# A change to a kernel

A Trainium2 kernel in raw Bass. Each change is traced through the code before it is run; then its result is given, and at the end why.

## The inputs

From the reference program:

~~~python
kernel_name = 'mk_adj_preln_d1_adj_r2_e80e70'
~~~

The reference program's inputs, by name, type and shape:

~~~text
x: float32 [2048, 256]
adj: int32 [2048, 2048]
nodemask: int32 [2048]
L0_gnn_h_target: float32 [2048, 256]
L0_gnn_ln1_scale: float32 [256]
L0_gnn_ln1_bias: float32 [256]
L0_gnn_Wq: float32 [256, 256]
L0_gnn_bq: float32 [256]
L0_gnn_Wk: float32 [256, 256]
L0_gnn_bk: float32 [256]
L0_gnn_Wv: float32 [256, 256]
L0_gnn_bv: float32 [256]
L0_gnn_Wo: float32 [256, 256]
L0_gnn_bo: float32 [256]
L0_gnn_ln2_scale: float32 [256]
L0_gnn_ln2_bias: float32 [256]
L0_gnn_W1: float32 [256, 1024]
L0_gnn_W2: float32 [1024, 256]
~~~

## The kernel

This version passes the check below. Parts that the changes do not touch are left out, as marked.

~~~python
from contextlib import ExitStack
import concourse.bass as bass
from concourse import mybir
ALU = mybir.AluOpType
ACT = mybir.ActivationFunctionType
AX = mybir.AxisListType
F32 = mybir.dt.float32
F32R = mybir.dt.float32r
I32 = mybir.dt.int32
P = 128
N = 2048
D = 256
H = 8
HD = D // H
F = 4 * D
EPS = 1e-5
NEG = 1e30
HUGE = 3e38
QSCALE = -float(HD) ** -0.5
NB = N // P
DC = D // P
FC = F // P
GT = 512
GB = GT // P
NG = N // GT
HG = P // HD
PAIR = 2 * P
NPAIR = N // PAIR
CH = 1024
UCH = 2 * N // CH
PCH = UCH * H
PAIRS_IN_BODY = 2
BCH = PAIRS_IN_BODY * PCH
BU = PAIRS_IN_BODY * H
TRIPS = NPAIR // PAIRS_IN_BODY
ROWS = UCH // 2
FULLS = 8
HALF = P // 2
TURNS = FULLS // 2
TBLOCKS = NB * ROWS // TURNS
VECTOR_FULLS = (0, 3, 4)
SCALAR_FULLS = (1, 2, 5, 6, 7)
PV_LAG = 2
SUM_LAG = PV_LAG + HG
DEN_STEP = 3
TURN_STEP = 5
PR = 4
PLACE = (0, 1, 3, 2)
MR = 16
CR = HG + 1
FR = 4
POOL_LOW = (1, 3)
VECTOR_LOW = tuple(f for f in range(FC) if f not in POOL_LOW)
def program(nc, x, adj, nodemask, h_target, ln1_scale, ln1_bias, Wq, bq, Wk, bk, Wv, bv, Wo, bo,
            ln2_scale, ln2_bias, W1, W2, out):
    with ExitStack() as ctx:
        def sb(name, shape, dt=F32):
            return ctx.enter_context(nc.sbuf_tensor(name, shape, dt))
        def sem(name):
            return ctx.enter_context(nc.semaphore(name))
        parts_scr = nc.dram_tensor("parts_scr", (2, D, N), F32).ap()
        bias_scr = nc.dram_tensor("bias_scr", (D,), F32).ap()
        ctx_scr = nc.dram_tensor("ctx_scr", (D, N), F32).ap()
        rden_scr = nc.dram_tensor("rden_scr", (NB, H, P), F32).ap()
        kst = sb("kst", [P, H, N], F32R)
        qst = sb("qst", [P, 2, H, PAIR], F32R)
        vals = sb("vals", [P, NB, D])
        prob = sb("prob", [P, PR, N])
        probT = sb("probT", [P, 2, NB, PAIR])
        mask = sb("mask", [P, 2, 2, N])
        cpart = sb("cpart", [P, CR, PAIR])
        csum = sb("csum", [P, PAIR])
        cin0 = sb("cin0", [P, DC, GT])
        cin1 = sb("cin1", [P, DC, GT])
        cin2 = sb("cin2", [P, DC, GT])
        htin = sb("htin", [P, GB, D])
        s1_row = sb("s1_row", [P, D])
        mv_t = sb("mv_t", [P, 2 * NG, GB, 2])
        rstd_t = sb("rstd_t", [P, 2 * NG, GB])
        wo = sb("wo", [P, DC, D])
        rows2 = sb("rows2", [P, 3, D])
        ident = sb("ident", [P, P])
        part_sel = sb("part_sel", [P, HD])
        minhalf = sb("minhalf", [P, MR])
        minrow = sb("minrow", [P, MR // 2])
        denrow = sb("denrow", [P, 2, 2, H])
        rden = sb("rden", [P, NB, H])
        rdenT = sb("rdenT", [2 * H, P])
        half_neg = sb("half_neg", [P, GB])
        nmask_i = wo[0:NB, 0, 0:P].bitcast(I32)
        nmask_r = wo[0:NB, 0, P:2 * P]
        bias_r = wo[0:5 * DC, 1, 0:P]
        bias_c = sb("bias_c", [P, 3 * DC])
        nmaskf = sb("nmaskf", [P, NB])
        kbias = sb("kbias", [P, DC])
        qbias_s = sb("qbias_s", [P, DC])
        stats = sb("stats", [P, GB, 6])
        mv = sb("mv", [P, 2, GB, 2])
        vareps = sb("vareps", [P, 2, GB])
        rstd = sb("rstd", [P, 2, GB])
        xs = [prob[:, 0:2, :].rearrange("p a (b d) -> p (a b) d", d=D), probT[:, 0, :, :]]
        turned_ring = prob[:, 2, :].rearrange("p (r c n) -> p r c n", r=2, c=DC)
        mask_i = prob[:, 3, :].bitcast(I32)
        spare = probT[:, 1, :, :].rearrange("p b t -> p (b t)")
        wqkv = spare[:, 0:3 * DC * D].rearrange("p (w c n) -> p w c n", w=3, c=DC)
        ofs = 3 * DC * D
        wo_early = spare[:, ofs:ofs + DC * D].rearrange("p (c n) -> p c n", c=DC)
        ofs += DC * D
        brow = spare[0:1, ofs:ofs + 3 * D].rearrange("p (r n) -> p r n", r=3)
        ofs += 3 * D
        small_f = spare[:, ofs:NB * PAIR]
        rest_bm = [htin[:, 0:2, :].rearrange("p b d -> p (b d)"), cin0[:, 0, :], cin0[:, 1, :],
                   cpart[:, 0:2, :].rearrange("p r t -> p (r t)")]
        bias_m = [[prob[:, 3, g * GT:(g + 1) * GT] for g in range(NG)], rest_bm]
        ring_hl = mask[:, 1, :, :].rearrange("p a n -> p (a n)").bitcast(F32R).rearrange(
            "p (r s n) -> p r s n", r=FR, s=2)
        kring = qst[:, :, :, :].rearrange("p b h t -> p (b h t)").rearrange("p (r s n) -> p r s n", r=FR, s=2)
        NS = 2 * NG
        stats_x = small_f[:, 0:6 * GB].rearrange("p (b s) -> p b s", s=6)
        stats_h = small_f[:, 6 * GB:12 * GB].rearrange("p (b s) -> p b s", s=6)
        ofs = 12 * GB
        mv_x = small_f[:, ofs:ofs + NS * GB * 2].rearrange("p (k b s) -> p k b s", k=NS, s=2)
        ofs += 2 * NS * GB
        eps_x, var_h, root_h, mean_r, nbias_h, nmean_x = (
            small_f[:, ofs + a * NS * GB:ofs + (a + 1) * NS * GB].rearrange("p (k b) -> p k b", k=NS)
            for a in range(6))
        mv_h, rstd_h = mv_t[:, :, :, :], rstd_t[:, :, :]
        w12 = mask[:, 0, :, :]
        k1 = kst[:, :, :].rearrange("p h n -> p (h n)")
        q1 = qst[:, :, :, :].rearrange("p b h t -> p b (h t)")
        w1h = q1[:, 0, :]
        w1l, w2h, w2l = (kst[:, h, :] for h in range(3))
        W1L_HEAD, W2H_HEAD, W2L_HEAD, HID_HEAD = range(4)
        NORM_PIECES = 2 * DC
        hidTh, hidTl = (k1[:, 3 * N + s * DC * GT:3 * N + (s + 1) * DC * GT].rearrange("p (c n) -> p c n", c=DC)
                        for s in range(2))
        gelh, gell = (k1[:, 4 * N + s * FC * GT:4 * N + (s + 1) * FC * GT].rearrange("p (c n) -> p c n", c=FC)
                      for s in range(2))
        rsps = [hid_place.bitcast(F32) for hid_place in (hidTh, hidTl, hidTh)]
        w1h_c, w1l_c = (w.rearrange("p (c f) -> p c f", c=DC) for w in (w1h, w1l))
        w2h_c, w2l_c = (w.rearrange("p (c d) -> p c d", c=FC) for w in (w2h, w2l))
        gel = prob[:, 0:2, :].rearrange("p a (c n) -> p (a c) n", n=GT)
        cin_rest = probT[:, :, :, :].rearrange("p b s t -> p (b s t)")[:, 0:DC * GT].rearrange(
            "p (c n) -> p c n", c=DC)
        cins = [cin0[:], cin1[:], cin2[:], cin_rest]
        rsps.append(probT[:, :, :, :].rearrange("p b s t -> p (b s t)")[:, DC * GT:2 * DC * GT].rearrange(
            "p (c n) -> p c n", c=DC))
        m1 = mask[:, 1, :, :].rearrange("p a n -> p (a n)")
        s2_bc, b2_bc, bo_bc = (rows2[:, k, :] for k in range(3))
        hid = m1[:, 1024:2048].rearrange("p (b d) -> p b d", d=D)
        xres = m1[:, 3072:4096].rearrange("p (b d) -> p b d", d=D)
        ht2 = vals[:, 0:2 * GB, :]
        score = [ctx.enter_context(nc.psum_tensor(f"score{i}", [P, CH], F32)) for i in range(2)]
        trA = ctx.enter_context(nc.psum_tensor("trA", [P, GT], F32))
        trB = ctx.enter_context(nc.psum_tensor("trB", [P, GT], F32))
        pv = ctx.enter_context(nc.psum_tensor("pv", [P, GT], F32))
        trC = ctx.enter_context(nc.psum_tensor("trC", [P, GT], F32))
        places = ((trA, trB), (pv, trC))
        bank = [score[0][:, 0:GT], score[0][:, GT:CH], score[1][:, 0:GT], score[1][:, GT:CH],
                trA[:, :], trB[:, :], pv[:, :], trC[:, :]]
        s_rows = sem("mask_and_biases_loaded")
        s_w1 = sem("ln1_scale_loaded")
        s_wq = sem("query_weights_loaded")
        s_wk = sem("key_weights_loaded")
        s_wv = sem("value_weights_loaded")
        s_wb = sem("bias_rows_loaded")
        s_wqs = sem("query_weights_scaled")
        s_mbi = sem("mask_spread_loaded")
        s_mb = sem("masked_bias_ready")
        s_neg = sem("mean_negated")
        s_ident = sem("identity_ready")
        s_brow = sem("bias_columns_loaded")
        s_browT = sem("bias_columns_turned")
        s_rowsf = sem("mask_as_float")
        s_rowsT = sem("mask_and_biases_turned")
        s_xin = [sem(f"group_loaded{g}") for g in range(2 * NG)]
        s_adj0 = sem("adj_loaded0")
        s_adj1 = sem("adj_loaded1")
        s_psel = sem("part_selector_ready")
        s_biases = sem("biases_copied")
        s_zero = sem("constants_zeroed")
        s_const = sem("constants_ready")
        s_stat = sem("stats_taken")
        s_mv1 = sem("moments_x")
        s_mv2 = sem("moments")
        s_pc = sem("pool_small_step")
        s_r2 = sem("rstd_ready")
        s_relu = sem("relu_done")
        s_xn = sem("normalised")
        s_cen = sem("target_centred_and_scaled")
        s_tp = sem("rows_transposed")
        s_tc = sem("transposes_shifted")
        s_prj = sem("projected")
        s_vp = sem("values_projected")
        s_hi = sem("high_part")
        s_lo = sem("low_part")
        s_ve = sem("values_copied")
        s_parts = [sem(f"parts_stored{r}") for r in range(FR + 2)]
        s_kst = [sem(f"keys_stacked{g}") for g in range(NG - 1)]
        s_klast = [sem(f"last_keys_stacked{hh}") for hh in range(HG)]
        s_own = sem("keys_copied_in_own_quadrant")
        s_bo = sem("value_bias_projected")
        s_bo1 = sem("output_bias_added")
        s_bo2 = sem("output_bias_ready")
        s_bst = sem("output_bias_stored")
        s_qst = [sem(f"queries_stacked{b}") for b in range(2)]
        s_q0 = sem("first_head_queries_stacked")
        s_htin = sem("targets_loaded")
        s_m0 = sem("first_mask_ready")
        s_m = sem("mask_ready")
        s_qk = sem("scores_ready")
        s_mx = sem("minimum_taken")
        s_nm = sem("minimum_of_row")
        s_exp = sem("exp_done")
        s_trD = sem("transposed_for_vector")
        s_trA = sem("transposed_for_scalar")
        s_evD = sem("copied_by_vector")
        s_evA = sem("copied_by_scalar")
        s_pv = sem("context_summed")
        s_ctx = sem("context_copied")
        s_sum = sem("parts_summed")
        s_sumc = sem("sums_copied")
        s_cst = [sem(f"context_stored{r}") for r in range(2)]
        s_den = sem("denominators")
        s_rt = sem("reciprocals_turned")
        s_rtc = sem("turned_reciprocals_copied")
        s_wol = sem("output_weights_loaded")
        s_w3 = sem("ln2_and_bias_loaded")
        s_w1l = sem("ffn_weights1_loaded")
        s_w2l = sem("ffn_weights2_loaded")
        s_w1s = sem("ffn_weights1_split")
        s_w2s = sem("ffn_weights2_split")
        s_cin = [sem(f"context_loaded{g}") for g in range(NG)]
        s_xr = sem("x_loaded")
        s_cn = sem("context_normalised")
        s_dst = sem("reciprocals_stored")
        s_rsp = [sem(f"reciprocals_spread{g}") for g in range(NG)]
        s_wo = sem("output_projected")
        s_h1 = sem("bias_added")
        s_h2 = sem("residual_added")
        s_st3 = sem("stats_taken3")
        s_mv3 = sem("moments3")
        s_p3 = sem("pool_small_step3")
        s_r3 = sem("rstd3_ready")
        s_n1 = sem("centred3")
        s_n2 = sem("ln2_affine")
        s_n3 = sem("ln2_masked")
        s_t3 = sem("ln2_transposed")
        s_c3 = sem("ln2_high_part")
        s_c3l = sem("ln2_low_part")
        s_f1 = sem("ffn1_done")
        s_g = sem("gelu_done")
        s_gl = sem("gelu_low_part_vector")
        s_glp = sem("gelu_low_part_pool")
        s_f2 = sem("ffn2_done")
        s_xh = sem("x_added")
        s_y1 = sem("ffn_added")
        s_out = sem("out_stored")
        def rows(a, g):
            return a.rearrange("(b p) d -> p b d", p=P)[:, g * GB:(g + 1) * GB, :]
        def wait(eng, s, value):
            if isinstance(value, int) and value <= 0:
                return
            eng.wait_ge(s, value)
        def turn_place(u, m):
            return places[(u + (1, 0, 0, 1)[m]) % 2]
        def product_place(u):
            return places[u % 2]
        def turned_bank(u, j):
            return turn_place(u, j // 2)[j % 2][:].rearrange("p (s t) -> p s t", t=HALF)
        def half_of_turned(u, j):
            c, m = divmod(j // 2, TURNS // ROWS)
            at = c * P + j % 2 * HALF
            return probT[:, u % 2, m * TBLOCKS:(m + 1) * TBLOCKS, at:at + HALF]
        def sum_at(v):
            return min(HG * (v + 1), NPAIR * H - 1)
        block = ctx.enter_context(nc.Block())
        STEPS = [("t", 0)] + [("s", g) for g in range(NG)] + [("t", g) for g in range(1, NG)]
        SOURCES = [k for k, (kind, _) in enumerate(STEPS) if kind == "s"]
        TARGETS = [k for k, (kind, _) in enumerate(STEPS) if kind == "t"]
        LAST_SOURCE = SOURCES[-1]
        def is_source(k):
            return STEPS[k][0] == "s"
        def sources_until(k):
            return sum(1 for j in SOURCES if j <= k)
        def targets_until(k):
            return k + 1 - sources_until(k)
        def tokens(k):
            return xs[k // NG][:, k % NG * GB:(k % NG + 1) * GB, :]
        def turned(k):
            return turned_ring[:, k % 2, :, :]
        def slice_of(k, c):
            return ((sources_until(k) if is_source(k) else targets_until(k)) - 1) * DC + c
        QUERY_SLOTS = (0, 1, 2, 3, 0, 1, 4, 5)
        def slot_of(k, c):
            return slice_of(k, c) % FR if is_source(k) else QUERY_SLOTS[slice_of(k, c)]
        def split_halves(k, c):
            r = slot_of(k, c)
            if r < FR:
                return (kring if is_source(k) else ring_hl)[:, r, :, :]
            return (cin1, cin2)[r - FR][:, :, :].bitcast(F32R)
        def stored_until(n):
            return [len([q for q in QUERY_SLOTS[:n] if q == r]) for r in range(FR + 2)]
        TURN_BANK = (0, 0, 0, 0, 0, 0, 4, 4)
        PROJECTION_BANK = (2, 6, 2, 6, 2, 6, 6, 6)
        def projection(k, m):
            return bank[PROJECTION_BANK[k] + m]
        def turn_bank(k, c):
            return bank[TURN_BANK[k] + c]
        QUADRANTS = (0, 0, 1, 1)
        KEY_QUADRANTS = (0, 1, 0, 1)
        def load_adj(sp, pair, s):
            b = 0 if s is s_adj0 else 1
            sp.dma_start(
                mask[:, b, :, :].bitcast(I32),
                adj[bass.ds(pair * PAIR, PAIR), :].rearrange("(b p) n -> p b n", p=P)).then_inc(s, 16)
        def load_queries(sp, pair, b, heads=slice(0, H), s=None):
            for quad in range(4):
                sp.dma_start(
                    qst[HD * quad:HD * (quad + 1), b, heads, :].bitcast(F32),
                    parts_scr[QUADRANTS[quad], :, bass.ds(pair * PAIR, PAIR)].rearrange(
                        "(h d) n -> d h n", d=HD)[:, heads, :]).then_inc(s_qst[b] if s is None else s, 16)
        @block.sync
        def _(sp):
            def load_rows(k):
                kind, g = STEPS[k]
                sp.dma_start(tokens(k), rows(x if kind == "s" else h_target, g)).then_inc(s_xin[k], 16)
            def load_weights(j, w, s):
                sp.dma_start(wqkv[:, j, :, :], w.rearrange("(c p) n -> p c n", p=P)).then_inc(s, 16)
# ... lines 330 to 348 left out
            def stack_quarter(k, hh, turn, s):
                g = STEPS[k][1]
                r = slice_of(k, 0) % FR
                quad = (hh + turn) % 4
                sp.dma_start(
                    kst[HD * quad:HD * (quad + 1), hh:H:HG, g * GT:(g + 1) * GT].bitcast(F32),
                    kring[HD * hh:HD * (hh + 1), r:r + DC, KEY_QUADRANTS[quad], :].bitcast(F32)
                ).then_inc(s, 16)
            def stack_keys(k):
                sp.wait_ge(s_lo, DC * (k + 1))
                for turn in range(1, 4):
                    for hh in range(HG):
                        stack_quarter(k, hh, turn, s_kst[STEPS[k][1]])
            def stack_last(hh):
                sp.wait_ge(s_lo, DC * (LAST_SOURCE + 1))
                for turn in range(1, 4):
                    stack_quarter(LAST_SOURCE, hh, turn, s_klast[hh])
            def store_queries(k):
                g = STEPS[k][1]
                for c in range(DC):
                    sp.wait_ge(s_lo, DC * k + c + 1)
                    sp.dma_start(
                        parts_scr[:, c * P:(c + 1) * P, g * GT:(g + 1) * GT].rearrange("s p n -> p s n"),
                        split_halves(k, c).bitcast(F32)).then_inc(s_parts[slot_of(k, c)], 16)
# ... lines 373 to 398 left out
            def store(i, v):
                p, c = v // DC, v % DC
                pair = i * PAIRS_IN_BODY + p
                sp.wait_ge(s_sumc, i * (BU // HG) + v + 1)
                sp.nop(nofuse=True)
                sp.dma_start(ctx_scr[c * P:(c + 1) * P, bass.ds(pair * PAIR, PAIR)],
                             csum[:]).then_inc(s_cst[v % 2], 16)
            def store_reciprocals(i, p):
                pair = i * PAIRS_IN_BODY + p
                sp.wait_ge(s_rtc, pair + 1)
                sp.nop(nofuse=True)
                sp.dma_start(rden_scr[bass.ds(pair * 2, 2), :, :].rearrange("b h q -> (b h) q"),
                             rdenT[:]).then_inc(s_dst, 16)
            def spread_reciprocals(g):
                sp.wait_ge(s_dst, 16 * (NPAIR // NG) * (g + 1))
                for h in range(H):
                    c, hh = h // HG, h % HG
                    sp.dma_start(
                        rsps[g][HD * hh:HD * (hh + 1), c, :].rearrange("p (b q) -> p b q", q=P),
                        rden_scr.rearrange("b h q -> h b q")[h:h + 1, g * GB:(g + 1) * GB, :].to_broadcast(
                            [HD, GB, P])).then_inc(s_rsp[g], 16)
            def refill(i, p):
                pair = i * PAIRS_IN_BODY + p
                sp.wait_ge(s_mx, pair * PCH + PCH)
                sp.nop(nofuse=True)
                load_adj(sp, pair + 2, (s_adj0, s_adj1)[p])
                sp.wait_ge(s_qk, pair * PCH + PCH)
                sp.nop(nofuse=True)
                load_queries(sp, pair + 2, p)
            def load_context(g):
                sp.dma_start(cins[g], ctx_scr[:, g * GT:(g + 1) * GT].rearrange("(c p) n -> p c n", p=P)
                             ).then_inc(s_cin[g], 16)
            def load_ahead():
                sp.wait_ge(s_mx, (NPAIR - 1) * PCH)
                for j, (w, s) in enumerate(((W1, s_w1l), (W2, s_w2l))):
                    sp.dma_start(w12[:, j, :].rearrange("p (c f) -> p c f", f=w.shape[1]),
                                 w.rearrange("(c p) f -> p c f", p=P)).then_inc(s, 16)
                sp.wait_ge(s_cst[0], 16 * (NPAIR - 1))
                sp.wait_ge(s_cst[1], 16 * (NPAIR - 2))
                for g in range(NG - 1):
                    load_context(g)
# ... lines 440 to 446 left out
            def body(i, first, last):
                for p in range(PAIRS_IN_BODY):
                    if not (first and p == 0):
                        store(i, DC * p - 1)
                    if not (first and p == 0):
                        store_reciprocals(i, p - 1)
                    store(i, DC * p)
                    if not last:
                        refill(i, p)
            body(0, True, False)
            with sp.Fori(1, TRIPS - 1) as i:
                body(i, False, False)
            i = TRIPS - 1
            store(i, -1)
            store_reciprocals(i, -1)
            store(i, 0)
            load_ahead()
            store(i, 1)
            sp.wait_ge(s_qk, (NPAIR - 1) * PCH + UCH * (HID_HEAD + 1))
            spread_reciprocals(0)
            spread_reciprocals(1)
# ... lines 468 to 471 left out
            def load_target(g):
                sp.wait_ge(s_h2, GB * g)
                sp.dma_start(htin[:], rows(h_target, g)).then_inc(s_htin, 16)
            sp.wait_ge(s_mx, NPAIR * PCH)
            sp.dma_start(xres, rows(x, 0)).then_inc(s_xr, 16)
            load_target(1)
            store(TRIPS, -1)
            store_reciprocals(TRIPS - 1, 1)
            for r in range(2):
                sp.wait_ge(s_cst[r], 16 * (NPAIR * DC // 2))
            load_context(NG - 1)
            spread_reciprocals(NG - 1)
# ... lines 484 to 497 left out
        def _(pool):
# ... lines 499 to 506 left out
            PIECES = 16
            step = [0]
            def small(ins):
                step[0] += 1
                ins.then_inc(s_pc, 1)
                pool.wait_ge(s_pc, step[0])
# ... lines 513 to 527 left out
            def convert(b, k, s, count):
                w = 2 * N // PIECES
                a = mask[:, b, :, :].rearrange("p a n -> p (a n)")[:, k * w:(k + 1) * w]
                pool.wait_ge(s, count)
                pool.nop(nofuse=True)
                pool.tensor_scalar(a, a.bitcast(I32), 0.0, NEG, ALU.is_equal, ALU.mult).then_inc(s_m, 1)
            WPIECES, SPLITS, SPLIT_FROM = 8, 4, 4
            NORM_FROM = 13
            def normalise(g):
                w = DC * GT // NORM_PIECES
                pool.wait_ge(s_cin[g], 16)
                pool.wait_ge(s_rsp[g], 16 * H)
                for k in range(NORM_PIECES):
                    c, at = k * w // GT, slice(k * w % GT, k * w % GT + w)
                    pool.tensor_tensor(cins[g][:, c, at], cins[g][:, c, at], rsps[g][:, c, at],
                                       ALU.mult).then_inc(s_cn, 1)
            def split_weights(j, low, k):
# ... lines 545 to 547 left out
                s, loaded = ((s_w1s, s_w1l), (s_w2s, s_w2l))[j]
                done = (NPAIR - 1) * PCH
                if not low:
                    if k == 0:
# ... lines 552 to 559 left out
            def stack_own(k, roots, quads=range(HG)):
                g = STEPS[k][1]
                r = slice_of(k, 0) % FR
                pool.wait_ge(s_lo, DC * (k + 1))
                pool.wait_ge(s_r2, roots)
                for hh in quads:
                    at = slice(HD * hh, HD * (hh + 1))
                    pool.tensor_copy(kst[at, hh:H:HG, g * GT:(g + 1) * GT],
                                     kring[at, r:r + DC, KEY_QUADRANTS[hh], :]).then_inc(s_own, 1)
                pool.wait_ge(s_own, HG * g + quads[-1] + 1)
# ... lines 570 to 599 left out
            body(0, False)
            for i in range(1, TRIPS - 1):
                body(i, False)
            body(TRIPS - 1, True)
            def norm3(g):
                b = g % 2
                pool.wait_ge(s_mv3, GB * (g + 1))
                small3(pool.tensor_scalar(vareps[:, b, :], mv[:, b, :, 1], EPS, None, ALU.add))
                if g >= 2:
                    pool.wait_ge(s_n2, GB * (g - 1))
                pool.tensor_tensor(rstd[:, b, :], vareps[:, b, :], half_neg[:], ALU.pow).then_inc(s_r3, 1)
            step3 = [0]
            def small3(ins):
                step3[0] += 1
                ins.then_inc(s_p3, 1)
                pool.wait_ge(s_p3, step3[0])
            def add_x(g):
                pool.wait_ge(s_n3, GB * (g + 1))
                pool.wait_ge(s_xr, 16 * (g + 1))
                for j in range(GB):
                    pool.tensor_tensor(xres[:, j, :], xres[:, j, :], ht2[:, g % 2 * GB + j, :], ALU.add).then_inc(s_xh, 1)
            def gelu_low(g):
                for f in POOL_LOW:
                    pool.wait_ge(s_g, 2 * (FC * g + f + 1))
                    pool.tensor_tensor(gell[:, f, :], gel[:, f, :], gelh[:, f, :].bitcast(F32),
                                       ALU.subtract).then_inc(s_glp, 1)
# ... lines 626 to 634 left out
        def _(act):
# ... lines 636 to 639 left out
            def relu(k):
                n = sources_until(k)
                act.wait_ge(s_neg, n - 1)
                for j in range(GB):
                    t = tokens(k)[:, j, :]
                    act.activation(t, t, ACT.Relu, bias=nmean_x[:, k, j:j + 1]).then_inc(s_relu, 1)
            def normalise(k):
                act.wait_ge(s_r2, k + 1)
                for j in range(GB):
                    t = tokens(k)[:, j, :]
                    act.activation(t, t, ACT.Identity, bias=nbias_h[:, k, j:j + 1],
                                   scale=rstd_h[:, k, j:j + 1]).then_inc(s_xn, 1)
            def high(k, c):
                act.wait_ge(s_prj, DC * k + c + 1)
                before = slice_of(k, c) - FR
                if before >= 0 and is_source(k):
                    act.wait_ge(s_kst[before // DC], 16 * 3 * HG)
                    act.wait_ge(s_own, HG * (before // DC + 1))
                elif not is_source(k) and stored_until(slice_of(k, c))[slot_of(k, c)]:
                    act.wait_ge(s_parts[slot_of(k, c)], 16 * stored_until(slice_of(k, c))[slot_of(k, c)])
                act.activation(split_halves(k, c)[:, 0, :], projection(k, c), ACT.Identity,
                               bias=(kbias if is_source(k) else qbias_s)[:, c:c + 1]).then_inc(s_hi, 1)
            def copy_values(k, half):
                at = STEPS[k][1] * GB + 2 * half
                act.wait_ge(s_vp, 2 * (sources_until(k) - 1) + half + 1)
                act.activation(vals[:, at:at + 2, :], bank[4 + half].rearrange("p (b d) -> p b d", d=D),
                               ACT.Copy).then_inc(s_ve, 1)
            normalise(0)
            act.wait_ge(s_wq, 16)
            act.activation(wqkv[:, 0, :, :], wqkv[:, 0, :, :], ACT.Copy, scale=QSCALE).then_inc(s_wqs, 1)
            normalise(1)
            relu(2)
            for k in range(LAST_SOURCE + 1):
                high(k, 0)
                high(k, 1)
                if k in SOURCES:
                    normalise(k + 1)
                if 1 <= k <= 2:
                    relu(k + 2)
                if k == LAST_SOURCE:
                    normalise(k + 2)
                if is_source(k):
                    copy_values(k, 0)
                    copy_values(k, 1)
            def exps(i, t):
                p, c, h = t // (ROWS * H), t % ROWS, t // ROWS % H
                wait(act, s_nm, i * (BCH // 2) + t + 1)
                if t % (ROWS * H) == 0:
                    wait(act, s_den, i * PAIRS_IN_BODY + p - 1)
                a = prob[:, PLACE[t % PR], :]
                act.activation(a, a, ACT.Exp, bias=minrow[:, t % (MR // 2):t % (MR // 2) + 1], scale=-1.0,
                               accum_out=denrow[:, p % 2, c, h:h + 1]).then_inc(s_exp, 1)
            def copy_full(i, u, j):
                at = SCALAR_FULLS.index(j)
                if isinstance(i, int) and i == 0 and u == 1 and at == 0:
                    act.wait_ge(s_bst, 16)
                if isinstance(i, int) and i == 0 and u == 0 and at == 0:
                    act.wait_ge(s_tp, DC * len(STEPS))
                if at == 0:
                    wait(act, s_pv, i * BU + u - 1)
                wait(act, s_trA, (i * BU + u) * len(SCALAR_FULLS) + at + 1)
                act.activation(half_of_turned(u, j), turned_bank(u, j), ACT.Copy).then_inc(s_evA, 1)
            def copy_context(i, u):
                wait(act, s_pv, i * BU + u + 1)
                n = i * BU + u
                if n >= CR and n % HG == CR % HG:
                    act.wait_ge(s_sum, n // HG)
                act.activation(cpart[:, n % CR, :], product_place(u)[0][:, 0:PAIR], ACT.Copy).then_inc(s_ctx, 1)
            def copy_sum(i, v):
                wait(act, s_sum, i * (BU // HG) + v + 1)
                wait(act, s_cst[(v + 1) % 2], 16 * (i * (BU // HG // 2) + (v + 1) // 2))
                at = sum_at(i * (BU // HG) + v)
                act.activation(csum[:], product_place(at)[1][:, 0:PAIR], ACT.Copy).then_inc(s_sumc, 1)
            def step(i, w, first, over):
                def due(lag):
                    return not (first and w < lag) and not (over and w >= lag)
                if due(1):
                    copy_full(i, w - 1, 1)
                    exps(i, ROWS * (w - 1) + 1)
                    copy_full(i, w - 1, 2)
                if due(SUM_LAG) and (w - SUM_LAG) % HG == 0:
                    copy_sum(i, (w - SUM_LAG) // HG)
                if due(PV_LAG):
                    copy_context(i, w - PV_LAG)
                if due(0):
                    exps(i, ROWS * w)
                if due(1):
                    copy_full(i, w - 1, 5)
                    copy_full(i, w - 1, 6)
                    copy_full(i, w - 1, 7)
            high(5, 0)
            high(5, 1)
            normalise(7)
            high(6, 0)
            exps(0, 0)
            high(6, 1)
            high(7, 0)
            high(7, 1)
            for w in range(1, BU):
                step(0, w, True, False)
            for i in range(1, TRIPS):
                for w in range(BU):
                    step(i, w, False, False)
            def copy_rest(j):
                act.wait_ge(s_trD, (NPAIR * H - 1) * len(VECTOR_FULLS) + VECTOR_FULLS.index(j) + 1)
                act.activation(half_of_turned(-1, j), turned_bank(-1, j), ACT.Copy).then_inc(s_evD, 1)
            exps(TRIPS, -1)
            copy_rest(0)
            copy_full(TRIPS, -1, 1)
            copy_full(TRIPS, -1, 2)
            copy_rest(3)
            copy_context(TRIPS, -2)
            copy_rest(4)
            for j in (5, 6, 7):
                copy_full(TRIPS, -1, j)
            copy_context(TRIPS, -1)
            def mask3(g):
                for j in range(GB):
                    act.wait_ge(s_n2, GB * g + j + 1)
                    if g >= 2:
                        act.wait_ge(s_xh, GB * (g - 1))
                    act.activation(ht2[:, g % 2 * GB + j, :], hid[:, j, :], ACT.Copy,
                                   scale=nmaskf[:, g * GB + j:g * GB + j + 1]).then_inc(s_n3, 1)
            def copy3(g):
                for c in range(DC):
                    act.wait_ge(s_t3, DC * g + c + 1)
                    if g == 0:
                        act.wait_ge(s_cn, NORM_PIECES * (NG - 1))
                    else:
                        act.wait_ge(s_f1, FC * g)
                        act.wait_ge(s_c3l, DC * g)
                    act.activation(hidTh[:, c, :], bank[2 + c], ACT.Copy).then_inc(s_c3, 1)
            def gelu(g):
                for f in range(FC):
                    act.wait_ge(s_f1, FC * g + f + 1)
                    if g >= 1:
                        act.wait_ge(s_f2, GB * g)
                    for dst in (gel[:, f, :], gelh[:, f, :]):
                        act.activation(dst, bank[4 + f % 2], ACT.Gelu_apprx_tanh).then_inc(s_g, 1)
            mask3(0)
            copy3(0)
            copy_sum(TRIPS, -1)
            for g in range(NG):
                gelu(g)
                if g + 1 < NG:
                    mask3(g + 1)
                    copy3(g + 1)
        @block.vector
        def _(dve):
            count = [0]
            def moments(k, src_stats, dst, s_dst):
                for j in range(GB):
                    dve.bn_stats(src_stats[:, j, :], tokens(k)[:, j, :]).then_inc(s_stat, 1)
                count[0] += GB
                dve.wait_ge(s_stat, count[0])
                for j in range(GB):
                    dve.bn_aggr(dst[:, k, j, :], src_stats[:, j, :]).then_inc(s_dst, 1)
            def moments_x(k):
                n = sources_until(k)
                dve.wait_ge(s_xin[k], 16)
                if n > 1:
                    dve.wait_ge(s_mv1, GB * (n - 1))
                moments(k, stats_x, mv_x, s_mv1)
                dve.wait_ge(s_mv1, GB * n)
                if k == SOURCES[0]:
                    for j in range(GB):
                        t = tokens(k)[:, j, :]
                        dve.tensor_scalar(t, t, mv_x[:, k, j, 0:1], 0.0, ALU.subtract, ALU.max).then_inc(s_relu, 1)
                else:
                    dve.tensor_scalar(nmean_x[:, k, :], mv_x[:, k, :, 0], -1.0, None, ALU.mult).then_inc(s_neg, 1)
            def moments_h(k):
                if is_source(k):
                    dve.wait_ge(s_relu, GB * sources_until(k))
                else:
                    dve.wait_ge(s_xin[k], 16)
                if k >= 1:
                    dve.wait_ge(s_mv2, GB * k)
                moments(k, stats_h, mv_h, s_mv2)
            def masked_bias(g):
                if g == 0:
                    dve.wait_ge(s_mbi, 16)
                    dve.wait_ge(s_biases, 3)
                for c in reversed(range(DC)):
                    dve.tensor_scalar(bias_m[c][g], mask_i[:, g * GT:(g + 1) * GT], 1.0, bias_c[:, c:c + 1],
                                      ALU.is_equal, ALU.mult).then_inc(s_mb, 1)
            def shift(k):
                g = STEPS[k][1]
                dve.wait_ge(s_mb, DC * (g + 1))
                for c in range(DC):
                    dve.wait_ge(s_tp, DC * k + c + 1)
                    if k >= 2 and c == 0:
                        dve.wait_ge(s_prj, DC * (k - 1))
                        wait(dve, s_vp, 2 * sources_until(k - 2))
                    dve.scalar_tensor_tensor(turned(k)[:, c, :], turn_bank(k, c), bias_c[:, 2 * DC + c:2 * DC + c + 1],
                                             bias_m[c][g], ALU.mult, ALU.add).then_inc(s_tc, 1)
            def low(k, chunks=range(DC)):
                for c in chunks:
                    dve.wait_ge(s_hi, DC * k + c + 1)
                    halves = split_halves(k, c)
                    dve.scalar_tensor_tensor(halves[:, 1, :], projection(k, c),
                                             (kbias if is_source(k) else qbias_s)[:, c:c + 1],
                                             halves[:, 0, :].bitcast(F32), ALU.add, ALU.subtract).then_inc(s_lo, 1)
            def output_bias():
                dve.wait_ge(s_wb, 48)
                dve.wait_ge(s_bo, 1)
                dve.tensor_tensor(brow[:, 2, :], projection(SOURCES[0], 0)[0:1, 0:D], brow[:, 0, :], ALU.add).then_inc(s_bo1, 1)
                dve.wait_ge(s_bo1, 1)
                dve.tensor_tensor(brow[:, 2, :], brow[:, 2, :], brow[:, 1, :], ALU.add).then_inc(s_bo2, 1)
            dve.wait_ge(s_rowsT, 1)
            dve.tensor_copy(nmaskf[:], bank[7][:, 0:NB]).then_inc(s_rowsT, 1)
            moments_h(0)
            moments_x(1)
            moments_h(1)
            masked_bias(0)
            shift(0)
            moments_x(2)
            shift(1)
            moments_h(2)
            low(0)
            moments_x(3)
            low(1)
            masked_bias(1)
            shift(2)
            moments_h(3)
            moments_x(4)
            low(2)
            output_bias()
            masked_bias(2)
            shift(3)
            moments_h(4)
            moments_h(5)
            low(3)
            masked_bias(3)
            shift(4)
            moments_h(6)
            moments_h(7)
            low(4)
            dve.tensor_reduce(part_sel[:], ident[:].rearrange("p (j d) -> p d j", d=HD), AX.X,
                              ALU.add).then_inc(s_psel, 1)
            dve.wait_ge(s_adj0, 16)
            m0 = mask[:, 0, :, :].rearrange("p a n -> p (a n)")
            dve.tensor_scalar(m0, m0.bitcast(I32), 0.0, NEG, ALU.is_equal, ALU.mult).then_inc(s_m0, 1)
            shift(5)
            def copy_full(i, u, j):
                at = VECTOR_FULLS.index(j)
                if isinstance(i, int) and i == 0 and u == 1 and at == 0:
                    dve.wait_ge(s_bst, 16)
                if isinstance(i, int) and i == 0 and u == 0 and at == 0:
                    dve.wait_ge(s_tp, DC * len(STEPS))
                if at == 0:
                    wait(dve, s_pv, i * BU + u - 1)
                wait(dve, s_trD, (i * BU + u) * len(VECTOR_FULLS) + at + 1)
                dve.tensor_copy(half_of_turned(u, j), turned_bank(u, j)).then_inc(s_evD, 1)
            def masked_min(i, n):
# ... lines 894 to 904 left out
                dve.tensor_tensor_reduce(
                    out=prob[:, PLACE[t % PR], half * CH:(half + 1) * CH], in0=score[n % 2][:],
                    in1=mask[:, p % 2, c, half * CH:(half + 1) * CH], scale=1.0, scalar=HUGE,
                    op0=ALU.add, op1=ALU.min, accum_out=minhalf[:, n % MR:n % MR + 1]).then_inc(s_mx, 1)
            def copy_reciprocals(pair, u):
                dve.wait_ge(s_rt, pair + 1)
                wait(dve, s_dst, 16 * pair)
                dve.tensor_copy(rdenT[:], product_place(u)[1][0:2 * H, PAIR:PAIR + P]).then_inc(s_rtc, 1)
            def denominators(i, p):
                pair = i * PAIRS_IN_BODY + p
                wait(dve, s_exp, (pair + 1) * ROWS * H)
                d = denrow[:, p % 2, :, :].rearrange("p b h -> p (b h)")
                o = rden[:].rearrange("p b h -> p (b h)")[:, bass.ds(pair * 2 * H, 2 * H)]
                dve.reciprocal(o, d).then_inc(s_den, 1)
            def centre(g, js=range(GB)):
                if g == 0 and 0 in js:
                    dve.wait_ge(s_w1, 16)
                    dve.wait_ge(s_htin, 16)
                elif g > 0:
                    dve.wait_ge(s_htin, 16 * (g + 1))
                for j in js:
                    dve.scalar_tensor_tensor(htin[:, j, :], htin[:, j, :], mv_h[:, TARGETS[g], j, 0:1], s1_row[:],
                                             ALU.subtract, ALU.mult).then_inc(s_cen, 1)
            def step(i, w, first, over):
                def due(lag):
                    return not (first and w < lag) and not (over and w >= lag)
# ... lines 931 to 935 left out
                if due(1):
                    copy_full(i, w - 1, 3)
                if i == TRIPS - 1 and w >= BU - GB:
                    centre(0, (w - (BU - GB),))
                if w % H == TURN_STEP and due(H):
# ... lines 941 to 960 left out
            for w in range(1, BU):
                step(0, w, True, False)
            for i in range(1, TRIPS):
                for w in range(BU):
                    step(i, w, False, False)
            def middle(g):
# ... lines 967 to 983 left out
                if g == 0:
                    denominators(TRIPS, -1)
                gelu_low(g - 1, 2)
                gelu_low(g - 1, 3)
# ... lines 988 to 1009 left out
            def back(g, j):
                if g >= 0:
                    dve.wait_ge(s_f2, GB * g + j + 1)
                    dve.wait_ge(s_xh, GB * g + j + 1)
                    dve.tensor_tensor(xres[:, j, :], bank[6 + j % 2][:, 0:D], xres[:, j, :],
                                      ALU.add).then_inc(s_y1, 1)
            def hidden_low(g):
                for c in range(DC):
                    dve.wait_ge(s_c3, DC * g + c + 1)
                    dve.tensor_tensor(hidTl[:, c, :], bank[2 + c], hidTh[:, c, :].bitcast(F32),
                                      ALU.subtract).then_inc(s_c3l, 1)
            def gelu_low(g, f):
                if g >= 0 and f not in POOL_LOW:
                    dve.wait_ge(s_g, 2 * (FC * g + f + 1))
                    dve.tensor_tensor(gell[:, f, :], gel[:, f, :],
                                      gelh[:, f, :].bitcast(F32), ALU.subtract).then_inc(s_gl, 1)
            middle(0)
            hidden_low(0)
            dve.wait_ge(s_sumc, NPAIR * DC)
            copy_reciprocals(NPAIR - 1, -1)
            for g in range(NG):
                if g + 1 < NG:
# ... lines 1032 to 1041 left out
        def _(pe):
# ... lines 1043 to 1047 left out
            def keep_busy(times):
                for _ in range(times):
                    pe.transpose(bank[4][:, 0:P], ident[:], ident[:])
# ... lines 1051 to 1094 left out
            def output_bias():
                pe.wait_ge(s_wb, 48)
                pe.wait_ge(s_lo, DC * SOURCES[0] + 1)
                for c in range(DC):
                    mm = pe.matmul(projection(SOURCES[0], 0)[0:1, 0:D], bias_c[:, DC + c:DC + c + 1], wo_early[:, c, :],
                                   start=(c == 0), stop=(c == DC - 1))
                mm.then_inc(s_bo, 1)
# ... lines 1102 to 1115 left out
            def scores(i, n):
                p, h, c, half = n // PCH, n // UCH % H, (n % UCH) // 2, n % 2
                wait(pe, s_mx, i * BCH + n - 1)
                for k in range(CH // GT):
                    at = half * CH + k * GT
                    mm = pe.matmul(score[n % 2][:, k * GT:(k + 1) * GT],
                                   qst[:, p % 2, h, c * P:(c + 1) * P], kst[:, h, at:at + GT],
                                   start=True, stop=True)
                mm.then_inc(s_qk, 1)
            def turn_probs(i, u, m):
# ... lines 1126 to 1140 left out
                elif n >= 1:
                    pe.wait_ge(s_ctx, n)
                    wait(pe, s_sumc, (n - 1) // HG)
                    wait(pe, s_rtc, (n + 1 - TURN_STEP) // H)
                if m % (TURNS // ROWS) == 0:
                    pe.wait_ge(s_exp, t + 1)
                place = turn_place(n, m)
                for b in range(TBLOCKS):
                    col = (at * TBLOCKS + b) * P
                    for half in range(2):
                        rows_of = slice(half * HALF, (half + 1) * HALF)
                        mm = pe.transpose(place[half][:, b * HALF:(b + 1) * HALF],
                                          prob[rows_of, PLACE[t % PR], col:col + P], ident[rows_of, rows_of])
                        if b == TBLOCKS - 1:
                            mm.then_inc(s_trD if 2 * m + half in VECTOR_FULLS else s_trA, 1)
            def place_free(n):
                over = 0 if n == NPAIR * H - 1 else 1
                pe.wait_ge(s_evD, (n + 1) * len(VECTOR_FULLS) + over)
                pe.wait_ge(s_evA, (n + 1) * len(SCALAR_FULLS) + over)
            def context(i, u):
                h = u % H
                n = i * BU + u
                place_free(n)
                dst = product_place(n)[0]
                for k in range(NB // HG):
                    for j in range(HG):
                        sblk = HG * k + j
                        mm = pe.matmul(dst[HD * j:HD * (j + 1), 0:PAIR], vals[:, sblk, h * HD:(h + 1) * HD],
                                       probT[:, u % 2, sblk, :], start=(k == 0), stop=(k == NB // HG - 1))
                mm.then_inc(s_pv, 1)
            def sum_parts(i, v):
                v = i * (BU // HG) + v
                pe.wait_ge(s_ctx, HG * (v + 1))
                dst = product_place(sum_at(v))[1]
                for j in range(HG):
                    mm = pe.matmul(dst[HD * j:HD * (j + 1), 0:PAIR], part_sel[:], cpart[:, (HG * v + j) % CR, :],
                                   start=True, stop=True)
                mm.then_inc(s_sum, 1)
            def turn_reciprocals(pair, u):
                pe.wait_ge(s_den, pair + 1)
                pe.matmul(product_place(u)[1][0:2 * H, PAIR:PAIR + P],
                          rden[:, 2 * pair:2 * pair + 2, :].rearrange("p b h -> p (b h)"), ident[:],
                          start=True, stop=True).then_inc(s_rt, 1)
            def step(i, w, first, over):
                def due(lag):
                    return not (first and w < lag) and not (over and w >= lag)
                if due(0):
                    if w % H == 0:
                        pe.wait_ge(s_qst[w // H], 64 * (i + 1))
                    if i == 0 and w < HG:
                        keys_ready(w)
                    scores(i, UCH * w)
                if due(1):
                    turn_probs(i, w - 1, 0)
                if due(0):
                    scores(i, UCH * w + 1)
                if due(1):
                    turn_probs(i, w - 1, 1)
                if due(SUM_LAG) and (w - SUM_LAG) % HG == 0:
                    place_free(i * BU + w - PV_LAG)
                    sum_parts(i, (w - SUM_LAG) // HG)
                if due(PV_LAG):
                    context(i, w - PV_LAG)
                if w % H == TURN_STEP and due(H):
                    turn_reciprocals((i * BU + w) // H - 1, w - PV_LAG)
                if due(0):
                    scores(i, UCH * w + 2)
                if due(1):
                    turn_probs(i, w - 1, 2)
                    turn_probs(i, w - 1, 3)
                if due(0):
                    scores(i, UCH * w + 3)
            def keys_ready(hh):
                pe.wait_ge(s_klast[hh], 16 * 3)
                pe.wait_ge(s_own, HG * (NG - 1) + hh + 1)
            project(5, 0)
            pe.wait_ge(s_tc, (LAST_SOURCE + 2) * DC)
            pe.wait_ge(s_lo, (LAST_SOURCE + 1) * DC)
            for g in range(NG - 1):
                pe.wait_ge(s_kst[g], 16 * 3 * HG)
            pe.wait_ge(s_q0, 64)
            keys_ready(0)
            scores(0, 0)
            turn(6)
            project(5, 1)
            scores(0, 1)
            project(6, 0)
            scores(0, 2)
            turn(7)
            project(6, 1)
            scores(0, 3)
            project(7, 0)
            project(7, 1)
            pe.wait_ge(s_qst[0], 64)
            pe.wait_ge(s_psel, 1)
            for w in range(1, BU):
                step(0, w, True, False)
            for i in range(1, TRIPS):
                for w in range(BU):
                    step(i, w, False, False)
            def project_out(g, js=range(GB)):
                if g == 0:
                    pe.wait_ge(s_wol, 16)
                    pe.wait_ge(s_mx, NPAIR * PCH - 1)
                else:
                    pe.wait_ge(s_h1, GB * g)
                pe.wait_ge(s_cn, NORM_PIECES * (g + 1))
                for j in js:
                    for c in range(DC):
                        mm = pe.matmul(bank[j // 2][:, D * (j % 2):D * (j % 2) + D],
                                       cins[g][:, c, j * P:(j + 1) * P], wo[:, c, :],
                                       start=(c == 0), stop=(c == DC - 1))
                    mm.then_inc(s_wo, 1)
            def drained():
                pe.wait_ge(s_evD, NPAIR * H * len(VECTOR_FULLS))
                pe.wait_ge(s_evA, NPAIR * H * len(SCALAR_FULLS))
                pe.wait_ge(s_ctx, NPAIR * H)
            def turn3(g):
                for c in range(DC):
                    for j in range(GB):
                        if c == 0:
                            pe.wait_ge(s_n3, GB * g + j + 1)
                        mm = pe.transpose(bank[2 + c][:, j * P:(j + 1) * P],
                                          ht2[:, g % 2 * GB + j, c * P:(c + 1) * P], ident[:])
                    mm.then_inc(s_t3, 1)
            def split_products(dst, w, a, first, last):
                (wh, wl), (ah, al) = w, a
                pe.matmul(dst, wh, ah, start=first, stop=False)
                pe.matmul(dst, wh, al, start=False, stop=False)
                return pe.matmul(dst, wl, ah, start=False, stop=last)
            def ffn1(g):
                pe.wait_ge(s_c3l, DC * (g + 1))
                if g == 0:
                    pe.wait_ge(s_w1s, 2 * 8)
                for f in range(FC):
                    if g * FC + f >= 2:
                        pe.wait_ge(s_g, 2 * (g * FC + f - 1))
                    for c in range(DC):
                        at = slice(f * P, (f + 1) * P)
                        mm = split_products(bank[4 + f % 2], (w1h_c[:, c, at], w1l_c[:, c, at]),
                                            (hidTh[:, c, :], hidTl[:, c, :]), c == 0, c == DC - 1)
                    mm.then_inc(s_f1, 1)
            def ffn2(g, js):
                if g == 0 and 0 in js:
                    pe.wait_ge(s_w2s, 2 * 8)
                for j in js:
                    if GB * g + j >= 2:
                        pe.wait_ge(s_y1, GB * g + j - 1)
                    for f in range(FC):
                        if j == 0:
                            if f in POOL_LOW:
                                pe.wait_ge(s_glp, len(POOL_LOW) * g + POOL_LOW.index(f) + 1)
                            else:
                                pe.wait_ge(s_gl, len(VECTOR_LOW) * g + VECTOR_LOW.index(f) + 1)
                        at = slice(j * P, (j + 1) * P)
                        mm = split_products(bank[6 + j % 2][:, 0:D],
                                            (gelh[:, f, at], gell[:, f, at]),
                                            (w2h_c[:, f, :], w2l_c[:, f, :]), f == 0, f == FC - 1)
                    mm.then_inc(s_f2, 1)
            project_out(0)
            turn_probs(TRIPS, -1, 0)
            turn_probs(TRIPS, -1, 1)
            context(TRIPS, -2)
            turn_probs(TRIPS, -1, 2)
            turn_probs(TRIPS, -1, 3)
            project_out(1, (0, 1))
            context(TRIPS, -1)
            turn3(0)
            project_out(1, (2, 3))
            turn_reciprocals(NPAIR - 1, -1)
            sum_parts(TRIPS, -1)
            drained()
            for g in range(NG):
                ffn1(g)
                if g == 0:
                    pe.wait_ge(s_sumc, NPAIR * DC)
                    pe.wait_ge(s_rtc, NPAIR)
                ffn2(g, range(GB - 1))
                if g + 1 < NG:
                    turn3(g + 1)
                ffn2(g, (GB - 1,))
                if g + 2 < NG:
                    project_out(g + 2)
_INS = ["x", "adj", "nodemask", "L0_gnn_h_target", "L0_gnn_ln1_scale", "L0_gnn_ln1_bias",
        "L0_gnn_Wq", "L0_gnn_bq", "L0_gnn_Wk", "L0_gnn_bk", "L0_gnn_Wv", "L0_gnn_bv", "L0_gnn_Wo",
        "L0_gnn_bo", "L0_gnn_ln2_scale", "L0_gnn_ln2_bias", "L0_gnn_W1", "L0_gnn_W2"]
def kernel(**inputs):
    import numpy as np
    import concourse.bacc as bacc
    from concourse.bass_utils import run_bass_kernel_spmd
    nc = bacc.Bacc("TRN2", target_bir_lowering=False, num_devices=1, dynamic_dma_scratch_size=1024)
    arrays, args = {}, []
    for name in _INS:
        a = np.ascontiguousarray(inputs[name])
        arrays[f"in_{name}"] = a
        args.append(nc.dram_tensor(f"in_{name}", a.shape, mybir.dt.from_np(a.dtype), kind="ExternalInput").ap())
    out = nc.dram_tensor("out_0", (N, D), F32, kind="ExternalOutput").ap()
    program(nc, *args, out)
    r = run_bass_kernel_spmd(nc, [arrays], core_ids=[0])
    return r.results[0]["out_0"]
~~~

## The check

Each version is built for the chip and then run in the instruction-level simulator with its race detector on. The run must end, and the outputs must be finite and agree with the reference within bounds. A version can fail by a data race, a semaphore race, a deadlock, NaN or inf, wrong values, a read of memory that it has not written, or a refusal by the build. The simulator fills memory that was never written with NaN and refuses most reads of bytes that still belong to an earlier tile.

## Change 1, to the kernel above

~~~diff
--- before.py
+++ after.py
@@ -752,7 +752,6 @@
             copy_rest(4)
             for j in (5, 6, 7):
                 copy_full(TRIPS, -1, j)
-            copy_context(TRIPS, -1)
             def mask3(g):
                 for j in range(GB):
                     act.wait_ge(s_n2, GB * g + j + 1)
@@ -777,6 +776,7 @@
                     for dst in (gel[:, f, :], gelh[:, f, :]):
                         act.activation(dst, bank[4 + f % 2], ACT.Gelu_apprx_tanh).then_inc(s_g, 1)
             mask3(0)
+            copy_context(TRIPS, -1)
             copy3(0)
             copy_sum(TRIPS, -1)
             for g in range(NG):
@@ -1254,7 +1254,6 @@
             def drained():
                 pe.wait_ge(s_evD, NPAIR * H * len(VECTOR_FULLS))
                 pe.wait_ge(s_evA, NPAIR * H * len(SCALAR_FULLS))
-                pe.wait_ge(s_ctx, NPAIR * H)
             def turn3(g):
                 for c in range(DC):
                     for j in range(GB):
@@ -1313,6 +1312,7 @@
             for g in range(NG):
                 ffn1(g)
                 if g == 0:
+                    pe.wait_ge(s_ctx, NPAIR * H)
                     pe.wait_ge(s_sumc, NPAIR * DC)
                     pe.wait_ge(s_rtc, NPAIR)
                 ffn2(g, range(GB - 1))
~~~

### Trace

1. The hunks, in order.
   - ACT tail: `copy_context(TRIPS, -1)` leaves its place before `mask3(0)`. It touches `s_pv`, `pv` (bank 6), `cpart` and `s_ctx`.
   - ACT: the same call now sits between `mask3(0)` and `copy3(0)`.
   - PE `drained()`: `pe.wait_ge(s_ctx, NPAIR * H)` is removed, a wait for 64.
   - PE: that wait reappears after `ffn1(0)` and before `ffn2(0, ...)`.

2. Does the removed PE wait uncover a bank? Constants: NPAIR = 8, H = 8, BU = 16, TRIPS = 4, HG = 4. `sum_parts(TRIPS, -1)` has v = 4*4 - 1 = 15 and executes `pe.wait_ge(s_ctx, HG * (v + 1))`, which is 64. It stands before `drained()` in the PE queue. So `s_ctx` has reached 64 before `ffn1(0)` in either version, and both PE hunks change nothing in ordering.

3. Is bank 6 overwritten before the later copy? `context(TRIPS, -1)` has n = 63 and writes `product_place(63)[0]`, which is `places[1][0]` = `pv`. After it come `turn3(0)` in banks 2 and 3, `project_out(1, (2, 3))` in bank 1, `turn_reciprocals` in `trC` (bank 7) columns 256 to 383, and `sum_parts` in `trC` columns 0 to 255, behind `s_ctx` 64. `ffn1` uses banks 4 and 5. Bank 6 is next written by `ffn2`, behind step 2's wait. That question closes.

4. Is the `cpart` slot free? n = 63 gives slot 63 % 5 = 3, last filled by n = 58 and read by the sum with v = 14. At n = 61, 61 % 4 = 1 triggers `act.wait_ge(s_sum, 15)`, earlier on the same queue. The slot is free.

5. Is there a cycle? The moved copy now waits behind `mask3(0)`, which needs `s_n2` 1 to 4. The PE needs `s_h1` 4 for `project_out(1, (0, 1))`, then runs `context(TRIPS, -1)`, whose `place_free(63)` needs `s_evD` 192 and `s_evA` 320. Those come from `copy_rest` and `copy_full`, still ahead of `mask3(0)`. `turn3(0)` needs only `s_n3`. `sum_parts` needs the moved copy, which precedes `copy3(0)`. `copy3(0)` needs `s_t3` and `s_cn` 12, the latter from groups 0 to 2. The last sum feeds only group 3. No cycle shows in the printed lines.

6. What did the old position give to `mask3(0)`? `copy_context(TRIPS, -1)` begins with `wait(act, s_pv, i * BU + u + 1)`, which is `s_pv` >= 64, the end of the last `context`. `mask3(0)` writes `ht2[:, g % 2 * GB + j, :]`, and `ht2 = vals[:, 0:2 * GB, :]`; so for j = 0 to 3 it overwrites `vals[:, 0:4, :]`. The last `context` has h = 63 % 8 = 7 and reads `vals[:, sblk, 224:256]` for sblk 0 to 15, including blocks 0 to 3. These are the same bytes.

7. Does another wait order that read before the write? The highest `s_pv` wait that the queue now keeps ahead of the write is that of `copy_context(TRIPS, -2)`, with `s_pv` >= 63. `mask3(0)` waits for `s_n2` >= j + 1; its `s_xh` wait needs g >= 2. By its names `s_n2` descends from `s_wo`, `s_h1`, `s_h2`, the moments and `s_r3`. The PE work under it is `project_out(0)`, which is queued before `context(TRIPS, -1)`.

8. The PE even waits for `s_h1` 4 in `project_out(1, (0, 1))` before issuing the last context. After that increment, DVE and Pool continue with norm 2 while the PE runs two output projections and 16 context matmuls. Nothing printed makes `s_n2` wait for `s_pv` 64. The body of `middle` is partly left out, so a wait inside it cannot be excluded. The copies feeding `place_free(63)` finish before `mask3(0)`, but they only permit the context to start. The Trainium skill's architecture overview states that engines run in parallel and are ordered only by semaphores, so the PE read and ACT write of `vals` are unordered.

9. Does the later `s_pv` wait help? It now follows all four `mask3(0)` writes in the ACT stream, so it cannot protect them. `turn3(0)` following the context on PE orders only PE's read of the new `ht2`, not ACT's write.

10. Weighing: banks, `cpart`, counts and progress hold. The write-after-read on `vals[:, 0:4, 224:256]` has lost its only printed ordering. A bad schedule would also corrupt head 7 of the last query pair, but the unordered access comes first. The forecast is a data race.

Verdict before the run: it fails with a data race (chance of passing: 6 in 100).

### Result

The version failed with a data race.

~~~text
RaceCondition: Single-core race (core 0)
WRITE(vals) without proper synchronization with prior op READ(vals) which is PE instruction #5847, but this WRITE is only synchronized with PE instructions through #5842.
Prior Instruction I-11920 :  PE Matmult wait:S[copied_by_scalar]>=320 out=[dt.float32@pv_set:[[512, 32], [1, 256]]] in=[dt.float32@probT_set+4096:[[8192, 128], [1, 256]], dt.float32@vals_set+224:[[4096, 128], [1, 32]]] start_tensor_calc=True stop_tensor_calc=False tile_size=(128, 32) tile_position=(0, 0) 
Current Instruction I-2815 : ACT Activation wait:S[ln2_affine]>=1 out=[dt.float32@vals_set:[[4096, 128], [1, 256]]] in=[dt.float32@mask_set+5120:[[8192, 128], [1, 256]], 0, dt.float32@nmaskf_set:[[16, 128], [1, 1]], 0] func=ActivationFunctionType.Copy  update:S[ln2_masked]++1
  Fi
~~~

## Trying a fix

Step 6 found this fault. In the prior PE line, `vals_set+224`, `probT_set+4096` and `copied_by_scalar` >= 320 identify the last context; the current ACT line, waiting for `ln2_affine` >= 1, is the first `mask3(0)` write. It needs `s_pv` >= 64 before it.

~~~diff
--- before.py
+++ after.py
@@ -776,4 +776,5 @@
                     for dst in (gel[:, f, :], gelh[:, f, :]):
                         act.activation(dst, bank[4 + f % 2], ACT.Gelu_apprx_tanh).then_inc(s_g, 1)
+            act.wait_ge(s_pv, NPAIR * H)
             mask3(0)
             copy_context(TRIPS, -1)
~~~

The count 64 arrives with the final context matmul, so every old read of `vals` ends before `mask3(0)` writes. The original copy waited for the same count at this place, after the same bank copies, so this wait adds no cycle. The copy still follows the mask, and `sum_parts` still waits for it. A left-out `s_n2` producer depending on `s_ctx` 64 is the remaining, unlikely risk. Chance of passing: 95 in 100.

The patched version passed the check.

The run confirms that waiting for `s_pv` 64 before `mask3(0)` closes the race; the patched version was not run on a chip. The patch cures the fault and keeps the moved copy after `mask3(0)`. It gives up overlap of `mask3(0)` with the last context, including its reads of blocks 4 to 15. `mask3(1)`, which overwrites blocks 4 to 7, follows on the same queue and is covered too.

## Why change 1 failed

The deciding rule is the Trainium skill's architecture overview: engines run in parallel and only semaphores order them. Before the change, the wait inside `copy_context(TRIPS, -1)` also protected every later ACT write to `vals`, because it came first in that queue. A chip is exposed to the same race, with wrong head 7 sums possible (not run).

The trace in hindsight. The forecast was right. Step 6 decided it by finding the overlap of `ht2` with the last context's reads and the lost `s_pv` wait for 64. Steps 7 and 8 rested on the partly left-out `middle` and on semaphore names for the chain behind `s_n2`. The message settles that doubt: it reports the write as ordered behind PE only through #5842. The patched version keeps both PE hunks and the moved copy, so it supports steps 2 to 5 under the simulator. Step 10's corruption was not run; the patched version lacks that hazard.

To carry over. When a call with a semaphore wait is moved later in an engine's queue, list every buffer that the instructions it used to precede read or write, aliases such as `ht2` over `vals` included. Wherever such an access conflicts with one that the moved wait used to put before it, check that some other wait or chain of waits still orders the two.
